# A change to a kernel

A Trainium2 kernel in raw Bass. Each change is traced through the code before it is run; then its result is given, and at the end why.

## The inputs

From the reference program:

~~~python
kernel_name = 'mk_flamingo_gated_d2_seqx_r8_9332f6'
~~~

The reference program's inputs, by name, type and shape:

~~~text
x: float32 [16, 128, 128]
ctx_512: float32 [16, 77, 64]
g_xattn: float32 [2]
g_ffn: float32 [2]
L0_xattn_Wq: float32 [128, 128]
L0_xattn_Wkv: float32 [256, 64]
L0_xattn_Wo: float32 [128, 128]
L0_ffn_gate_w: float32 [128, 8]
L0_ffn_w1: float32 [8, 128, 512]
L0_ffn_w2: float32 [8, 512, 128]
L1_xattn_Wq: float32 [128, 128]
L1_xattn_bq: float32 [128]
L1_xattn_Wk: float32 [64, 128]
L1_xattn_bk: float32 [128]
L1_xattn_Wv: float32 [64, 128]
L1_xattn_bv: float32 [128]
L1_xattn_Wo: float32 [128, 128]
L1_xattn_bo: float32 [128]
L1_ffn_Wr: float32 [8, 128]
L1_ffn_br: float32 [8]
L1_ffn_W1: float32 [8, 512, 128]
L1_ffn_b1: float32 [8, 512]
L1_ffn_W2: float32 [8, 128, 512]
L1_ffn_b2: float32 [8, 128]
L1_ffn_gamma: float32 [128]
L1_ffn_beta: float32 [128]
~~~

## The kernel

This version passes the check below. Parts that the changes do not touch are left out, as marked.

~~~python
from contextlib import ExitStack
import concourse.bass as bass
from concourse import mybir
F32 = mybir.dt.float32
I32 = mybir.dt.int32
U32 = mybir.dt.uint32
BF16 = mybir.dt.bfloat16
ALU = mybir.AluOpType
ACT = mybir.ActivationFunctionType
AX = mybir.AxisListType
P = 128
B = 16
D = 128
T = 128
KL = 77
C = 64
H = 16
HD = D // H
E = 8
F = 512
FC = F // P
EPS = 1e-5
SCALE = HD ** -0.5
NTOK = B * T
NPAIR = 2 * NTOK
REGION = P + NTOK
ROW = D + 2
NT = 39
UN = 4
VW = 18
VB = H * VW
VPAD = 32 - VW
G = 4
DEEP = 9
L_GROUPS = ((0, 2), (2, 6), (6, 10), (10, 14), (14, 16))
class Step:
    def __init__(self, c, i=None):
        self.c, self.i = c, i
    def back(self, n):
        return Step(self.c - n, self.i)
    def at(self, mult, add=0):
        v = self.c * mult + add
        return v if self.i is None else self.i * (UN * mult) + v
    def lap(self, n, mult, add=0):
        v = (self.c // n) * mult + add
        return v if self.i is None else self.i * (UN // n * mult) + v
    def slot(self, n):
        return self.c % n
class Stage:
    def __init__(self, sem, n, every=1, base=0):
        self.sem, self.n, self.every, self.base = sem, n, every, base
    def wait(self, eng, b, k=None):
        v = b.lap(self.every, self.n, self.base + (self.n if k is None else k))
        if not isinstance(v, int) or v > self.base:
            eng.wait_ge(self.sem, v)
class Ring:
    def __init__(self, sems, per, n=0):
        self.sems, self.per = sems, per
        self.done = [per * len(range(r, n, UN)) for r in range(UN)]
    def __getitem__(self, r):
        return self.sems[r]
    def wait(self, eng, b):
        r = b.slot(UN)
        v = b.lap(UN, self.per, self.per + self.done[r])
        if not isinstance(v, int) or v > self.done[r]:
            eng.wait_ge(self.sems[r], v)
def pipeline(eng, n, lead, deep, step):
    trips = (n - lead) // UN
    for s in range(lead):
        step(Step(s))
    with eng.Fori(0, trips) as i:
        for u in range(UN):
            step(Step(lead + u, i))
    for s in range(lead + trips * UN, n + deep):
        step(Step(s))
def build(nc, a, out):
    ctx = ExitStack()
    with ctx:
        def sb(name, shape, dt=F32):
            return ctx.enter_context(nc.sbuf_tensor(name, shape, dt))
        def sem(name):
            return ctx.enter_context(nc.semaphore(name))
# ... lines 83 to 85 left out
        wa2 = sb("wa2", [P, E * F])
# ... lines 87 to 90 left out
        kz = sb("kz", [P, G, B * KL])
# ... lines 92 to 95 left out
        def part(user, p, n, dt=F32):
            words = n if dt == F32 else n // 2
            o = taken[user]
            taken[user] += words
            assert o + words <= 5300
            ap = room[0:p, o:o + words]
            return ap if dt == F32 else ap.bitcast(dt)
# ... lines 103 to 151 left out
        t_ec = sb("t_ec", [P, NT])
# ... lines 153 to 156 left out
        xgT = [part("experts", P, P) for r in range(2)]
        w1s = [part("experts", P, F) for r in range(2)]
        hidT = [part("experts", P, FC * P) for r in range(2)]
        o_sb = [part("experts", P, D) for r in range(UN)]
# ... lines 161 to 173 left out
        onesb = sb("onesb", [P, P], BF16)
# ... lines 175 to 189 left out
        zero_row = sb("zero_row", [P, ROW])
# ... lines 191 to 203 left out
        bo_row = sb("bo_row", [1, D])
        bq = sb("bq", [P, 1])
        bqs = sb("bqs", [P, 1])
        gam = sb("gam", [P, D])
        bet = sb("bet", [P, D])
        b1_in = sb("b1_in", [32, P])
        b1_res = part("experts", 32, P)
        b1_p = sb("b1_p", [32, 3, P], BF16)
        biases = kz[:, :, :].rearrange("p j n -> p (j n)").bitcast(BF16)
        b1x = biases[0:3 * FC, 0:E * F]
        oh12 = sb("oh12", [3 * FC, FC, P], BF16)
        b2_in = sb("b2_in", [E, D])
        b2_res = part("experts", E, D)
        b2_p = sb("b2_p", [E, 3, D], BF16)
        b2r = biases[0:3, E * F:2 * E * F]
        bank = [ctx.enter_context(nc.psum_tensor(f"bank{i}", [P, 512], F32)) for i in range(8)]
        xg_dram = nc.dram_tensor("xg_rows", [E * REGION, ROW], F32, kind="Internal").ap()
        o_dram = [nc.dram_tensor(f"o_rows{l}", [NPAIR + NT * P, D], F32, kind="Internal").ap() for l in range(2)]
        ld = {k: sem("ld_" + k) for k in
              ("x0", "x1", "x2", "x3", "ctx", "w0", "g0", "w1", "wa1", "wa2", "wb1", "wb2", "bias")}
        phase = sem("phase")
# ... lines 225 to 229 left out
        def tell(eng, name):
            eng.sem_inc(told[name], 1)
        def hear(eng, name):
            eng.wait_ge(told[name], 1)
        counts = {e: 0 for e in own}
        def linker(eng, name):
            def link(ins):
                counts[name] += 1
                ins.then_inc(own[name], 1)
                eng.wait_ge(own[name], counts[name])
            return link
        ONE = dict(cmb=2, ln1=2, rs1=3, xn=1, t1=1, c1=1, q=1, qe=1, sc=4, mx=4, mp=2, mt=1, mtc=1, st=4, ex=4,
                   pv=4, od=1, ot=1, rc=2, nt=1, ns=1, wo=1, x2=1,
                   xt=1, xtc=1, id=3, wc=1, m1=1, act=1, m2=1, oc=1)
        PAIR = dict(f1=4, rs2=2, f2=2, t2=1, c2=1, lg=1, f3=9, ew=1, rk=1, f4=9)
        both = {k: sem(f"s_{k}") for k in ONE | PAIR}
        per_tile = ("xt", "xtc", "id", "wc", "m1", "act", "m2", "oc")
        layers = [
            {k: Stage(both[k], n, 1, l * n * (NT if k in per_tile else 0 if k == "cmb" else B)) for k, n in ONE.items()}
            | {k: Stage(both[k], n, 2, l * n * (B // 2)) for k, n in PAIR.items()}
# ... lines 250 to 254 left out
        def rings(name, per, n):
            sems = [sem(f"{name}{r}") for r in range(UN)]
            return [Ring(sems, per, l * n) for l in range(2)]
# ... lines 258 to 260 left out
        s_sc = [sem(f"s_sc{r}") for r in range(2)]
        SC_LAYER = 64 * B // 4
        block = ctx.enter_context(nc.Block())
        def end_phase(eng):
            eng.drain().then_inc(phase, 1)
        def apart(eng):
            eng.nop(nofuse=True)
        def seq(b):
            return slice(b.c * D, (b.c + 1) * D)
        def live(b):
            return 0 <= b.c < B
        def steps(step):
            for s in range(B + DEEP):
                step(Step(s))
        def by_group(ap, o):
            return ap[:, :].rearrange("p (g r) -> p g r", g=G)[:, :, o:o + G]
        def live_pair(b):
            return b.c % 2 == 1 and live(b)
        def row(v):
            return v.rearrange("(o d) -> o d", o=1)
        LATE = [
            (wq[1][:, :], a["L1_xattn_Wq"]), (w_nat[:, 2, :], a["L1_xattn_Wo"]),
            (wk[1][0:C, :], a["L1_xattn_Wk"]), (wk[1][C:C + 1, :], row(a["L1_xattn_bk"])),
            (wv[1][0:C, :], a["L1_xattn_Wv"]), (wv[1][C:C + 1, :], row(a["L1_xattn_bv"])),
            (wr_nat[:, :], a["L1_ffn_Wr"]), (bo_row[:, :], row(a["L1_xattn_bo"])),
            (bq[:, :], a["L1_xattn_bq"].rearrange("(d o) -> d o", o=1)),
            (br[:, :], a["L1_ffn_br"].partition_broadcast(P)),
            (gam[:, :], a["L1_ffn_gamma"].partition_broadcast(P)),
            (bet[:, :], a["L1_ffn_beta"].partition_broadcast(P)),
            *[(b1_in[E * g:E * (g + 1), :], a["L1_ffn_b1"][:, g * P:(g + 1) * P]) for g in range(FC)], (b2_in[:, :], a["L1_ffn_b2"]),
        ]
        w_turned, w_copied = sem("w_turned"), sem("w_copied")
        def tile_live(t):
            return t.i is not None or 0 <= t.c < NT
        @block.sync
        def _(sp):
            def load(dst, src, key):
                sp.dma_start(dst, src).then_inc(ld[key], 16)
            load(ctx_nat[:, :, :], a["ctx_512"].rearrange("b k c -> k b c"), "ctx")
            load(wkv_nat[:, :, :], a["L0_xattn_Wkv"].rearrange("(s o) c -> o s c", s=2), "w0")
# ... lines 301 to 309 left out
            def load_rest():
                load(wa1[:, :].rearrange("p (e f) -> p e f", e=E), a["L0_ffn_w1"].rearrange("e d f -> d e f"), "wa1")
                load(wa2[:, :].rearrange("p (e c d) -> p e c d", e=E, c=FC),
                     a["L0_ffn_w2"].rearrange("e (c p) d -> p e c d", p=P), "wa2")
                with nc.allow_non_contiguous_dma(reason="two biases of 128 numbers, reordered"):
                    for dst, src in LATE:
                        load(dst, src, "w1")
                load(wb1[:, :].rearrange("p (e c d) -> p e c d", e=E, c=FC),
                     a["L1_ffn_W1"].rearrange("e (c p) d -> p e c d", p=P), "wb1")
                load(wb2[:, :].rearrange("p (e f) -> p e f", e=E), a["L1_ffn_W2"].rearrange("e d f -> d e f"), "wb2")
            def attention():
                S = layers[1]
                for c in range(B):
                    s = Step(c)
                    S["cmb"].wait(sp, s.back(UN))
                    for k in range(2):
                        sp.dma_start(ob[s.slot(UN)][:, k, :], o_dram[0][k * NTOK + c * T:k * NTOK + (c + 1) * T, :])\
                            .then_inc(s_ob[s.slot(UN)], 16)
            def load_tiles(l):
                S = layers[l]
                hear(sp, f"tiles{l}")
                for r in range(2):
                    sp.wait_ge(s_sc[r], 64 + SC_LAYER * (l + 1))
                row = sp.alloc_register(f"row{l}")
                def tile(t):
                    S["xt"].wait(sp, t.back(UN))
                    apart(sp)
                    S["id"].wait(sp, t.back(UN))
                    apart(sp)
                    sp.reg_load(row, r_row[0:1, bass.ds(t.at(1), 1)])
                    r = sp.snap(row, min_val=0, max_val=E * REGION - P)
                    sp.dma_start(xg[t.slot(UN)][:, :], xg_dram[bass.ds(r, P), :]).then_inc(s_xg[l][t.slot(UN)], 16)
                pipeline(sp, NT, UN, 0, tile)
            load_rest()
            load_tiles(0)
            sp.wait_ge(phase, 8)
            attention()
            hear(sp, "late")
            layers[1]["ex"].wait(sp, Step(B - 1))
            for i in range(3):
                for c in range(FC):
                    n = 3 * c + i
                    load(b1x[n:n + 1, :].rearrange("p (e f) -> p e f", e=E)[:, :, 0:P],
                         b1_p[E * c:E * (c + 1), i, :], "bias")
                load(b2r[i:i + 1, :].rearrange("p (e f) -> p e f", e=E)[:, :, 0:D], b2_p[:, i, :], "bias")
            load_tiles(1)
            sp.wait_ge(phase, 16)
            def pair_rows(k, g):
                return o_dram[1][k * NTOK + 4 * g * T:k * NTOK + 4 * (g + 1) * T, :].rearrange("(b p) d -> p b d", b=4)
            for g in range(4):
                for k in range(2):
# ... lines 361 to 366 left out
        def _(pool):
            link = linker(pool, "pool")
            def fill(out_, pattern, base, mult, keep=ALU.not_equal, value=1.0):
                link(pool.affine_select(out=out_, in_=out_, compare_op=keep, fill=value, base=base,
                                        pattern=pattern, channel_multiplier=mult))
            def iota(out_, pattern, base, mult):
                pool.iota(out_, pattern=pattern, base=base, channel_multiplier=mult,
                          allow_small_or_imprecise_dtypes=True).then_inc(own["pool"], 1)
                counts["pool"] += 1
            link(pool.memset(ident[:, :], 0.0))
# ... lines 377 to 399 left out
                link(pool.memset(mxp[r][:, :], 0.0))
            link(pool.memset(one_row[:, :], 1.0))
            link(pool.memset(wide[:, :], 1.0))
            link(pool.memset(tri[:, :], 1.0))
            fill(tri[:, :], [[1, P]], 0, -1, ALU.is_gt, 0.0)
            link(pool.memset(onesb[:, :], 1.0))
            link(pool.memset(oh12[:, :, :], 1.0))
            fill(oh12[:, :, :], [[-3, FC], [0, P]], 0, 1, ALU.is_ge, 0.0)
            fill(oh12[:, :, :], [[3, FC], [0, P]], 2, -1, ALU.is_ge, 0.0)
            for e in range(E):
                pool.dma_start(xg_dram[e * REGION:e * REGION + P, :], zero_row[:, :]).then_inc(s_sc[e % 2], 16)
            link(pool.memset(lt8[:, :, :], 1.0))
            fill(lt8[:, :, :], [[1, E], [-1, E]], 0, 0, ALU.is_ge, 0.0)
            iota(iota8[:, :], [[1, E]], 0, 0)
            iota(regoff[:, :], [[REGION, E]], P, 0)
            iota(iota16[:, :], [[P, B]], 0, 0)
            iota(iotat[:, :], [[1, NT]], 0, 0)
# ... lines 417 to 421 left out
            tell(pool, "consts")
            def rsqrt(stage_, b, out_, tmp, var, exp_):
                apart(pool)
                pool.tensor_scalar(tmp, var, EPS, None, ALU.add).then_inc(stage_.sem, 1)
                stage_.wait(pool, b, 1)
                pool.tensor_tensor(out_, tmp, exp_, ALU.pow).then_inc(stage_.sem, 1)
            def attention(l):
                S = layers[l]
                def scatter(b, j, ks=(0, 1)):
                    at = b.c - 1 + j
                    for k in ks:
                        pool.indirect_dma_start(
                            out=xg_dram, in_=xfa[:, at, :], in_offset=None,
                            out_offset=bass.IndirectOffsetOnAxis(ap=slots[:, at, k:k + 1], axis=0),
                        ).then_inc(s_sc[b.c // 2 % 2], 16)
                def step(s):
                    b2, b6, b8, b9 = (s.back(n) for n in (2, 6, 8, 9))
                    if live_pair(b6):
                        S["f1"].wait(pool, b6)
                        rsqrt(S["rs2"], b6, frs[:, :, 1], frs[:, :, 0], fmv[:, :, 1], mhalf[:, 0:2])
                        S["rs2"].wait(pool, b6)
                        for j in range(2):
                            pool.tensor_scalar(xfa[:, b6.c - 1 + j, 0:D], x[:, seq(b6.back(1 - j))], fmv[:, j, 0:1],
                                               frs[:, j, 1:2], ALU.subtract, ALU.mult).then_inc(S["f2"].sem, 1)
                    if live(s):
                        r, rs = s.slot(2), S["rs1"]
                        S["ln1"].wait(pool, s)
                        S["xn"].wait(pool, s.back(2))
                        rsqrt(rs, s, rstd[r][:, 1:2], rstd[r][:, 0:1], mv[r][:, 1:2], mhalf[:, 0:1])
                        rs.wait(pool, s, 2)
                        pool.tensor_scalar(rstd[r][:, 2:3], mv[r][:, 0:1], -1.0, rstd[r][:, 1:2], ALU.mult, ALU.mult)\
                            .then_inc(rs.sem, 1)
                    if live(b2):
                        r = b2.slot(2)
                        hi = by_group(mxp[r], 0)
                        lo = by_group(mxp[r], G)
                        m = mx[r][:, :].rearrange("p (i j) -> p i j", i=G)
                        S["mx"].wait(pool, b2)
                        S["mt"].wait(pool, b2.back(2))
                        pool.tensor_copy(hi, m).then_inc(S["mp"].sem, 1)
                        S["mp"].wait(pool, b2, 1)
                        pool.tensor_tensor(lo, m, hi, ALU.subtract).then_inc(S["mp"].sem, 1)
                    if live_pair(b8):
                        S["f4"].wait(pool, b8, 4)
                        S["f2"].wait(pool, b8)
                        scatter(b8, 0, (0,))
                        if b8.c == B - 1:
                            scatter(b8, 0, (1,))
                            scatter(b8, 1)
                    if live_pair(b9) and b9.c < B - 1:
                        scatter(b9, 0, (1,))
                        scatter(b9, 1)
                return step
            def scatter_tiles(l):
                S = layers[l]
                def tile(t):
                    S["oc"].wait(pool, t)
                    S["id"].wait(pool, t)
                    apart(pool)
                    pool.indirect_dma_start(
                        out=o_dram[l], in_=o_sb[t.slot(UN)][:, :], in_offset=None,
                        out_offset=bass.IndirectOffsetOnAxis(ap=ids[t.slot(UN)][:, :], axis=0),
                    ).then_inc(s_os[l][t.slot(UN)], 16)
# ... lines 485 to 494 left out
            def finish(b):
                pool.wait_ge(l_nrm, b + 1)
                pool.tensor_tensor(nrm[:, b, :], nrm[:, b, :], gam[:, :], ALU.mult).then_inc(l_gam, 1)
                pool.wait_ge(l_gam, b + 1)
                pool.tensor_tensor(res[:, b, :], nrm[:, b, :], x[:, b * D:(b + 1) * D], ALU.add).then_inc(l_res, 1)
# ... lines 500 to 515 left out
        def _(pe):
            link = linker(pe, "pe")
            def mm(out_, lhsT, rhs, start=True, stop=True):
                return pe.matmul(out_, lhsT, rhs, start=start, stop=stop)
            def tr(out_, in_, n, idn=ident):
                return pe.transpose(out_, in_, idn[0:n, 0:n])
            def set_up(l):
                if l == 0:
                    hear(pe, "ident")
                    pe.wait_ge(ld["w0"], 16 * 3)
                    tr(bank[0][:, 0:P], w_nat[:, 0, :], P)
                    tr(bank[0][0:C, P:2 * P], wkv_nat[:, 0, :], P)
                    link(tr(bank[0][0:C, 2 * P:3 * P], wkv_nat[:, 1, :], P))
                    tell(pe, "wT")
                    pe.wait_ge(ld["ctx"], 16)
                    for b in range(B):
                        ins = tr(bank[2 + b // 6][0:C, b % 6 * KL:(b % 6 + 1) * KL], ctx_nat[:, b, :], KL)
                    link(ins)
                    tell(pe, "ctxT")
                    hear(pe, "w")
                    hear(pe, "rows")
                    hear(pe, "ctxS")
                    k0, v_banks = 5, (2, 3, 4, 0)
                else:
                    pe.wait_ge(ld["w1"], 16 * len(LATE))
                    S = layers[0]
                    S["x2"].wait(pe, Step(B - 1))
                    k0, v_banks = 0, (3, 4, 5, 6)
                    tr(bank[0][:, 464:464 + E], wr_nat[:, :], E)
                    mm(bank[2][:, 308:308 + D], perm_id[:, :], w_nat[:, 2, :])
                for g in range(3):
                    n = min(6, B - 6 * g) * KL
                    ins = mm(bank[k0 + g][:, 0:n], wk[l][:, :], ctxT[:, 6 * g * KL:6 * g * KL + n])
                link(ins)
                tell(pe, f"k{l}")
                if l == 0:
                    hear(pe, "perm")
                    link(tr(bank[1][:, 0:P], wo_perm[:, :], P))
                    tell(pe, "woT")
                for b in range(B):
                    ins = mm(bank[v_banks[b // 4]][0:KL, b % 4 * D:(b % 4 + 1) * D], ctxT[:, b * KL:(b + 1) * KL], wv[l][:, :])
                link(ins)
                tell(pe, f"v{l}")
            def attention(l):
                S = layers[l]
                def scores_for_max(b, gs):
                    S["qe"].wait(pe, b)
                    if b.c == 0 and 0 in gs:
                        hear(pe, f"kzd{l}")
                        hear(pe, f"kza{l}")
                    for g in gs:
                        S["ex"].wait(pe, b.back(1), g + 1)
                        rows32 = slice(32 * g, 32 * g + 32)
                        mm(bank[g][:, 0:G * KL], q_s[b.slot(2)][rows32, :],
                           kz[rows32, :, b.c * KL:(b.c + 1) * KL]).then_inc(S["sc"].sem, 1)
                def keep_clock(n):
                    for _ in range(n):
                        mm(bank[5][:, 2 * T:4 * T], identb[:, :], wide[:, :])
                def scores(b, js):
                    for j in js:
                        for g in range(G):
                            if j == 0:
                                S["mx"].wait(pe, b, g + 1)
                            rows32 = slice(32 * g, 32 * g + 32)
                            mm(bank[g][0:KL, j * T:(j + 1) * T], kz[rows32, j, b.c * KL:(b.c + 1) * KL],
                               q_s[b.slot(2)][rows32, :], j == 0, False)
                def less_max(b):
                    S["mtc"].wait(pe, b)
                    for j in range(G):
                        for g in range(G):
                            rows32 = slice(32 * g, 32 * g + 32)
                            ins = mm(bank[g][0:KL, j * T:(j + 1) * T], less[rows32, j, :], mxs[rows32, :],
                                     False, j == G - 1)
                            if j == G - 1:
                                ins.then_inc(S["st"].sem, 1)
# ... lines 591 to 603 left out
                def step(s):
# ... lines 605 to 631 left out
                        tr(bank[4][:, 0:P], xn[b1.slot(2)][:, :], P).then_inc(S["t1"].sem, 1)
# ... lines 633 to 656 left out
                        ins.then_inc(S["t2"].sem, 1)
                    if live_pair(b7):
# ... lines 659 to 663 left out
                        mm(r1, onesb[:, :], mb[:, 0, :], False, False)
                        mm(r1, onesb[:, :], cum[:, :], False, True).then_inc(S["rk"].sem, 1)
                return step
            def experts(l):
                S = layers[l]
                e_reg = [pe.alloc_register(f"expert{l}_{k}") for k in range(UN)]
                def load_expert(t):
                    apart(pe)
                    pe.reg_load(e_reg[t.slot(UN)], r_exp[0:1, bass.ds(t.at(1), 1)])
                def expert_of(t):
                    return pe.snap(e_reg[t.slot(UN)], min_val=0, max_val=(E - 1) * F)
                def step(s):
                    t1, t2 = s.back(1), s.back(2)
                    if tile_live(s):
                        s_xg[l].wait(pe, s)
                        S["xtc"].wait(pe, s.back(1))
                        tr(bank[0][:, 0:P], xg[s.slot(UN)][:, 0:D], P).then_inc(S["xt"].sem, 1)
                        load_expert(s)
                    if tile_live(t1):
                        S["xtc"].wait(pe, t1)
                        S["act"].wait(pe, t1.back(2))
                        bk = bank[1 + t1.slot(2)]
                        if l == 1:
                            mm(bk[:, :], b1x[:, bass.ds(expert_of(t1), P)],
                               oh12[:, :, :].rearrange("p c n -> p (c n)"), True, False)
                        S["wc"].wait(pe, t1)
                        for c in range(FC):
                            ins = mm(bk[:, c * P:(c + 1) * P], w1s[t1.slot(2)][:, c * P:(c + 1) * P],
                                     xgT[t1.slot(2)][:, :], l == 0, l == 0 or c == FC - 1)
                        ins.then_inc(S["m1"].sem, 1)
                    if tile_live(t2):
                        S["act"].wait(pe, t2)
                        S["oc"].wait(pe, t2.back(2))
                        bk, e2 = bank[5 + t2.slot(2)], expert_of(t2)
                        if l == 1:
                            mm(bk[:, 0:D], onesb[0:3, :], b2r[:, bass.ds(e2, D)], True, False)
                        for c in range(FC):
                            ins = mm(bk[:, 0:D], hidT[t2.slot(2)][:, c * P:(c + 1) * P],
                                     wa2[:, bass.ds(e2 + c * D, D)], l == 0 and c == 0, c == FC - 1)
                        ins.then_inc(S["m2"].sem, 1)
                return step
            set_up(0)
            hear(pe, "woS")
            hear(pe, "consts")
            pe.wait_ge(ld["g0"], 16 * 3)
            for l in range(2):
                S = layers[l]
# ... lines 711 to 714 left out
                if l == 0:
                    set_up(1)
                    pe.wait_ge(ld["wa1"], 16)
                    pe.wait_ge(ld["wa2"], 16)
                else:
                    pe.wait_ge(ld["wb1"], 16)
                    pe.wait_ge(ld["wb2"], 16)
                    for g in range(2 * E):
                        src = (wb1 if g < E else wb2)[:, g % E * F:(g % E + 1) * F]
                        if g >= 4:
                            pe.wait_ge(w_copied, g - 3)
                        for c in range(FC):
                            ins = tr(bank[g % 4][:, c * P:(c + 1) * P], src[:, c * P:(c + 1) * P], P)
                        ins.then_inc(w_turned, 1)
                end_phase(pe)
                pe.wait_ge(phase, 4 + 8 * l)
                if l == 1:
                    pe.wait_ge(ld["bias"], 16 * (3 * FC + 3))
                pipeline(pe, NT, 8, 2, experts(l))
                end_phase(pe)
                pe.wait_ge(phase, 8 + 8 * l)
        @block.scalar
        def _(act):
            link = linker(act, "act")
            def copy(out_, in_):
                return act.activation(out_, in_, ACT.Copy)
            def heads(l, c, g, src):
                return copy(v_h[:, 4 * c:4 * c + 4, G * g:G * g + G, HD * (g % 2):HD * (g % 2) + HD],
                            src.rearrange("p (b g j d) -> p g b j d", b=4, g=G, j=G)[:, g])
            def set_up(l):
                if l == 0:
                    hear(act, "ctxT")
                    for g in range(3):
                        n = min(6, B - 6 * g) * KL
                        link(copy(ctxT[0:C, 6 * g * KL:6 * g * KL + n], bank[2 + g][0:C, 0:n]))
                    tell(act, "ctxS")
                    hear(act, "perm")
                    act.wait_ge(ld["g0"], 16 * 3)
                    link(act.activation(tg[:, :], g_in[:, :], ACT.Tanh))
                    tell(act, "tg")
                    chunks, k0, v_banks = (1,), 5, (2, 3, 4, 0)
                else:
                    chunks, k0, v_banks = (0, 1, 2), 0, (3, 4, 5, 6)
                hear(act, f"k{l}")
                for g in chunks:
                    n = min(6, B - 6 * g) * KL
                    for j in range(G):
                        link(act.activation(kz[:, j, 6 * g * KL:6 * g * KL + n], bank[k0 + g][:, 0:n], ACT.Identity,
                                            scale=mask[:, j:j + 1], bias=zero_row[:, 0:1]))
                if l == 0:
                    hear(act, "woT")
                    link(copy(wo[0][:, :], bank[1][:, 0:P]))
                    tell(act, "woS")
                else:
                    link(copy(gate[1][:, :], bank[0][:, 464:464 + E]))
                    link(copy(wo[1][:, :], bank[2][:, 308:308 + D]))
                tell(act, f"kza{l}")
                hear(act, f"v{l}")
                if l == 0:
                    hear(act, "vz")
                for c in range(2):
                    for g in range(G):
                        link(heads(l, c, g, bank[v_banks[c]][0:KL, :]))
                tell(act, f"va{l}")
            def attention(l):
                S = layers[l]
                def exps(b, g):
                    S["st"].wait(act, b, g + 1)
                    S["pv"].wait(act, b.back(2), g + 1)
                    act.activation(probs[b.slot(2)][g][:, :], bank[g][0:KL, :], ACT.Exp).then_inc(S["ex"].sem, 1)
                def step(s):
                    b1, b3, b4, b5, b6, b7 = (s.back(n) for n in (1, 3, 4, 5, 6, 7))
                    if live(b3):
                        S["mt"].wait(act, b3)
                        S["st"].wait(act, b3.back(1))
                        copy(mxs[:, :], bank[4][:, 2 * P:2 * P + T // 2].bitcast(BF16)).then_inc(S["mtc"].sem, 1)
                    if live(b3):
                        exps(b3, 0)
                    if live(b5):
                        S["nt"].wait(act, b5)
                        S["wo"].wait(act, b5.back(1))
                        copy(ons[:, :], bank[6][:, 2 * P:3 * P]).then_inc(S["ns"].sem, 1)
                    if live(b3):
                        exps(b3, 1)
                    if live(b1):
                        S["t1"].wait(act, b1)
                        S["q"].wait(act, b1.back(1))
                        copy(xnT[:, :], bank[4][:, 0:P]).then_inc(S["c1"].sem, 1)
                    if live(b3):
                        exps(b3, 2)
                        exps(b3, 3)
                    if live(b1):
                        S["q"].wait(act, b1)
                        S["st"].wait(act, b1.back(2))
                        if l == 0:
                            ins = act.activation(q_s[b1.slot(2)][:, :], bank[4][:, P:2 * P], ACT.Copy, scale=SCALE)
                        else:
                            ins = act.activation(q_s[b1.slot(2)][:, :], bank[4][:, P:2 * P], ACT.Identity,
                                                 scale=SCALE, bias=bqs[:, :])
                        ins.then_inc(S["qe"].sem, 1)
                    if live_pair(b7):
                        S["f3"].wait(act, b7, 9)
                        act.activation(gexp[:, :], gap[:, :], ACT.Exp).then_inc(S["ew"].sem, 1)
                    if live(b4):
                        S["pv"].wait(act, b4)
                        S["ot"].wait(act, b4.back(1))
                        copy(od[:, :], bank[5][:, 0:2 * T]).then_inc(S["od"].sem, 1)
                    if live(s):
                        S["rs1"].wait(act, s)
                        S["t1"].wait(act, s.back(2))
                        r = s.slot(2)
                        act.activation(xn[r][:, :], x[:, seq(s)], ACT.Identity, scale=rstd[r][:, 1:2],
                                       bias=rstd[r][:, 2:3]).then_inc(S["xn"].sem, 1)
                    if live_pair(b6):
                        S["t2"].wait(act, b6)
                        S["lg"].wait(act, b6.back(2))
                        copy(xfT[:, :], bank[7][:, 0:2 * P]).then_inc(S["c2"].sem, 1)
                return step
            def experts(l):
                S = layers[l]
                func = ACT.Gelu_apprx_tanh if l == 0 else ACT.Relu
                def step(s):
                    if tile_live(s):
                        S["xt"].wait(act, s)
                        S["m1"].wait(act, s.back(2))
                        copy(xgT[s.slot(2)][:, :], bank[0][:, 0:P]).then_inc(S["xtc"].sem, 1)
                    t = s.back(1)
                    if tile_live(t):
                        S["m1"].wait(act, t)
                        S["m2"].wait(act, t.back(2))
                        act.activation(hidT[t.slot(2)][:, :], bank[1 + t.slot(2)][:, :], func).then_inc(S["act"].sem, 1)
                return step
            set_up(0)
            hear(act, "consts")
            for l in range(2):
                if l == 1:
                    hear(act, "late")
# ... lines 852 to 854 left out
                else:
                    for g in range(2 * E):
                        act.wait_ge(w_turned, g + 1)
                        dst = (wa1 if g < E else wa2)[:, g % E * F:(g % E + 1) * F]
                        copy(dst, bank[g % 4][:, :]).then_inc(w_copied, 1)
                end_phase(act)
                act.wait_ge(phase, 4 + 8 * l)
# ... lines 862 to 864 left out
            for n, (lo, hi) in enumerate(L_GROUPS):
                act.wait_ge(l_rs, 4 * n + 4)
                for b in range(lo, hi):
                    act.activation(nrm[:, b, :], mix[:, b, :], ACT.Identity, scale=lrs[:, 1, b:b + 1],
                                   bias=lrs[:, 3, b:b + 1]).then_inc(l_nrm, 1)
        @block.vector
        def _(_dve):
            dve = nc.vector
            link = linker(dve, "dve")
            def bc3(ap, n):
                return ap.unsqueeze(1).to_broadcast([P, n, ap.shape[1]])
            def inner(ap, n):
                return ap.unsqueeze(2).to_broadcast([P, ap.shape[1], n])
            def split3(out_, f, r):
                link(dve.tensor_copy(out_[:, 0, :], f))
                link(dve.tensor_tensor(r, f, out_[:, 0, :], ALU.subtract))
                link(dve.tensor_copy(out_[:, 1, :], r))
                link(dve.tensor_tensor(out_[:, 2, :], r, out_[:, 1, :], ALU.subtract))
            def order_heads(dst, src):
                for k in range(2):
                    link(dve.tensor_copy(dst.rearrange("p (k i c d) -> p k c i d", k=2, i=4, c=2)[:, k],
                                         src.rearrange("p (k c i d) -> p k c i d", k=2, i=4, c=2)[:, k]))
            def heads(c, g, src):
                return dve.tensor_copy(v_h[:, 4 * c:4 * c + 4, G * g:G * g + G, HD * (g % 2):HD * (g % 2) + HD],
                                       src.rearrange("p (b g j d) -> p g b j d", b=4, g=G, j=G)[:, g])
            def set_up(l):
                if l == 0:
                    link(dve.memset(wk[0][C:C + 1, :], 0.0))
                    link(dve.memset(wv[0][C:C + 1, :], 0.0))
                    hear(dve, "wT")
                    link(dve.tensor_copy(wk[0][0:C, :], bank[0][0:C, P:2 * P]))
                    link(dve.tensor_copy(wq[0][:, :], bank[0][:, 0:P]))
                    link(dve.tensor_copy(wv[0][0:C, :], bank[0][0:C, 2 * P:3 * P]))
                    tell(dve, "w")
                    order_heads(wo_perm[:, :], w_nat[:, 1, :])
                    hear(dve, "rows")
                    link(dve.tensor_reduce(mask[:, :], rows[:, :, :], AX.X, ALU.max))
                    order_heads(perm_id[:, :], ident[:, :])
                    tell(dve, "perm")
                    hear(dve, "k0")
                    for g in (0, 2):
                        n = min(6, B - 6 * g) * KL
                        for j in range(G):
                            link(dve.tensor_scalar(kz[:, j, 6 * g * KL:6 * g * KL + n], bank[5 + g][:, 0:n],
                                                   mask[:, j:j + 1], None, ALU.mult))
                    tell(dve, "kzd0")
                    v_banks = (2, 3, 4, 0)
                    hear(dve, "vz")
                else:
                    tell(dve, "kzd1")
                    v_banks = (3, 4, 5, 6)
                hear(dve, f"v{l}")
                for c in range(2, 4):
                    for g in range(G):
                        link(heads(c, g, bank[v_banks[c]][0:KL, :]))
                tell(dve, f"vd{l}")
            def late():
                link(dve.tensor_scalar(bqs[:, :], bq[:, :], SCALE, None, ALU.mult))
                split3(b1_p, b1_in[:, :], b1_res[:, :])
                split3(b2_p, b2_in[:, :], b2_res[:, :])
                link(dve.tensor_scalar(gam[:, :], gam[:, :], tg[:, 3:4], None, ALU.mult))
                link(dve.tensor_scalar(bet[:, :], bet[:, :], tg[:, 3:4], None, ALU.mult))
                tell(dve, "late")
            def norm_stats(stage_, b, src, st_, mv_, k0):
                apart(dve)
                dve.bn_stats(st_, src).then_inc(stage_.sem, 1)
                stage_.wait(dve, b, k0 + 1)
                apart(dve)
                dve.bn_aggr(mv_, st_).then_inc(stage_.sem, 1)
            def attention(l):
                S = layers[l]
                def step(s):
                    b2, b5, b7, b8 = (s.back(n) for n in (2, 5, 7, 8))
                    if live(s):
                        if l == 1:
                            cm = S["cmb"]
                            s_ob.wait(dve, s)
                            for k in range(2):
                                if k:
                                    cm.wait(dve, s, 1)
                                dve.scalar_tensor_tensor(x[:, seq(s)], ob[s.slot(UN)][:, k, :],
                                                         w01g[:, 2 * s.c + k:2 * s.c + k + 1], x[:, seq(s)],
                                                         ALU.mult, ALU.add).then_inc(cm.sem, 1)
                            cm.wait(dve, s, 2)
                        elif s.c % 4 == 0:
# ... lines 950 to 1012 left out
                    def maxima(gs):
                        r = b2.slot(2)
                        S["mp"].wait(dve, b2.back(2))
                        for g in gs:
                            S["sc"].wait(dve, b2, g + 1)
                            dve.tensor_reduce(mx[r][:, G * g:G * g + G],
                                              bank[g][:, 0:G * KL].rearrange("p (j k) -> p j k", j=G),
                                              AX.X, ALU.max).then_inc(S["mx"].sem, 1)
# ... lines 1021 to 1040 left out
                def total(out_, in_):
                    link(dve.tensor_reduce(out_, in_, AX.X, ALU.add))
# ... lines 1043 to 1062 left out
                link(ts(r_row[:, :], t_row[:, :], float(P), None, ALU.add))
                link(ts(r_exp[:, :], t_ec[:, :], float(F), None, ALU.mult))
                link(dve.scalar_tensor_tensor(t_valid[:, :], t_rel[:, :], iotap[:, :], t_j[:, :], ALU.add, ALU.is_ge))
                link(tt(t_alt[:, :], t_valid[:, :], altbase[:, :], ALU.mult))
                link(tt(t_alt[:, :], altbase[:, :], t_alt[:, :], ALU.subtract))
                tell(dve, f"tiles{l}")
            def experts(l):
                S = layers[l]
                w_reg = [dve.alloc_register(f"w_expert{l}_{k}") for k in range(UN)]
                def step(s):
                    if tile_live(s):
                        dve.reg_load(w_reg[s.slot(UN)], r_exp[0:1, bass.ds(s.at(1), 1)])
                        e = dve.snap(w_reg[s.slot(UN)], min_val=0, max_val=(E - 1) * F)
                        S["m1"].wait(dve, s.back(2))
                        apart(dve)
                        dve.tensor_copy(w1s[s.slot(2)][:, :], wa1[:, bass.ds(e, F)]).then_inc(S["wc"].sem, 1)
                    t = s.back(1)
                    if tile_live(t):
                        r, idt = t.slot(UN), S["id"]
                        s_xg[l].wait(dve, t)
                        b = t.back(UN)
                        s_os[l].wait(dve, b)
                        one = bass.ds(t.at(1), 1)
                        dve.tensor_scalar(idf[:, 0:1], xg[r][:, D + 1:D + 2], t_e[:, one], float(NTOK),
                                          ALU.not_equal, ALU.mult).then_inc(idt.sem, 1)
                        idt.wait(dve, t, 1)
                        dve.tensor_tensor(idf[:, 1:2], idf[:, 0:1], xg[r][:, D:D + 1], ALU.add).then_inc(idt.sem, 1)
                        idt.wait(dve, t, 2)
                        dve.tensor_scalar(ids[r][:, :], idf[:, 1:2], t_valid[:, one], t_alt[:, one],
                                          ALU.mult, ALU.add).then_inc(idt.sem, 1)
                    t = s.back(2)
                    if tile_live(t):
                        S["m2"].wait(dve, t)
                        b = t.back(UN)
                        s_os[l].wait(dve, b)
                        dve.tensor_copy(o_sb[t.slot(UN)][:, :], bank[5 + t.slot(2)][:, 0:D]).then_inc(S["oc"].sem, 1)
                return step
            set_up(0)
            hear(dve, "consts")
            hear(dve, "tg")
            for l in range(2):
                link(dve.memset(cum[:, :], 0.0))
# ... lines 1105 to 1107 left out
                S = layers[l]
                S["f4"].wait(dve, Step(B - 1))
                S["x2"].wait(dve, Step(B - 1))
                route(l)
                if l == 0:
                    set_up(1)
                end_phase(dve)
                dve.wait_ge(phase, 4 + 8 * l)
                pipeline(dve, NT, 8, 2, experts(l))
                end_phase(dve)
                if l == 0:
                    dve.wait_ge(ld["w1"], 16 * len(LATE))
                    late()
                else:
                    xv = x[:, :].rearrange("p (b d) -> p b d", b=B)
# ... lines 1123 to 1125 left out
            for b in range(B + 1):
                if b < B:
                    dve.wait_ge(l_row[b // 4], 32)
                    dve.scalar_tensor_tensor(mix[:, b, :], obx[:, 0, b, :], w01[:, 2 * b:2 * b + 1],
                                             xfa[:, b, 0:D], ALU.mult, ALU.add).then_inc(l_sum, 1)
                if b >= 1:
                    dve.wait_ge(l_sum, 3 * b)
                    dve.bn_aggr(lmv[:, b - 1, :], lst[:, (b - 1) % 2, :]).then_inc(l_mv, 1)
                if b < B:
                    dve.wait_ge(l_sum, 3 * b + 1)
                    dve.scalar_tensor_tensor(mix[:, b, :], obx[:, 1, b, :], w01[:, 2 * b + 1:2 * b + 2],
                                             mix[:, b, :], ALU.mult, ALU.add).then_inc(l_sum, 1)
                    dve.wait_ge(l_sum, 3 * b + 2)
                    dve.bn_stats(lst[:, b % 2, :], mix[:, b, :]).then_inc(l_sum, 1)
NAMES = ["x", "ctx_512", "g_xattn", "g_ffn", "L0_xattn_Wq", "L0_xattn_Wkv", "L0_xattn_Wo", "L0_ffn_gate_w", "L0_ffn_w1",
# ... lines 1141 to 1143 left out
def kernel(**inputs):
# ... lines 1145 to 1150 left out
    for name in NAMES:
        v = _np.ascontiguousarray(inputs[name])
        arrays[f"in_{name}"] = v
        args[name] = nc.dram_tensor(f"in_{name}", v.shape, _mybir.dt.from_np(v.dtype), kind="ExternalInput").ap()
    out = nc.dram_tensor("out_0", (B, T, D), _mybir.dt.float32, kind="ExternalOutput").ap()
# ... lines 1156 to 1159 left out
~~~

## The check

Each version is built for the chip and then run in the instruction-level simulator with its race detector on. The run must end, and the outputs must be finite and agree with the reference within bounds. A version can fail by a data race, a semaphore race, a deadlock, NaN or inf, wrong values, a read of memory that it has not written, or a refusal by the build. The simulator fills memory that was never written with NaN and refuses most reads of bytes that still belong to an earlier tile.

## Change 1, to the kernel above

~~~diff
--- before.py
+++ after.py
@@ -207,15 +207,9 @@
         gam = sb("gam", [P, D])
         bet = sb("bet", [P, D])
         b1_in = sb("b1_in", [32, P])
-        b1_res = part("experts", 32, P)
-        b1_p = sb("b1_p", [32, 3, P], BF16)
-        biases = kz[:, :, :].rearrange("p j n -> p (j n)").bitcast(BF16)
-        b1x = biases[0:3 * FC, 0:E * F]
-        oh12 = sb("oh12", [3 * FC, FC, P], BF16)
-        b2_in = sb("b2_in", [E, D])
-        b2_res = part("experts", E, D)
-        b2_p = sb("b2_p", [E, 3, D], BF16)
-        b2r = biases[0:3, E * F:2 * E * F]
+        b1_cols = sb("b1_cols", [P, FC * E])
+        b2_rows = kz[:, :, :].rearrange("p j n -> p (j n)")[:, 0:E * F]
+        r_col = sb("r_col", [P, NT], I32)
         bank = [ctx.enter_context(nc.psum_tensor(f"bank{i}", [P, 512], F32)) for i in range(8)]
         xg_dram = nc.dram_tensor("xg_rows", [E * REGION, ROW], F32, kind="Internal").ap()
         o_dram = [nc.dram_tensor(f"o_rows{l}", [NPAIR + NT * P, D], F32, kind="Internal").ap() for l in range(2)]
@@ -240,7 +234,7 @@
             return link
         ONE = dict(cmb=2, ln1=2, rs1=3, xn=1, t1=1, c1=1, q=1, qe=1, sc=4, mx=4, mp=2, mt=1, mtc=1, st=4, ex=4,
                    pv=4, od=1, ot=1, rc=2, nt=1, ns=1, wo=1, x2=1,
-                   xt=1, xtc=1, id=3, wc=1, m1=1, act=1, m2=1, oc=1)
+                   xt=1, xtc=1, id=3, wc=1, m1=1, act=FC, m2=1, oc=1)
         PAIR = dict(f1=4, rs2=2, f2=2, t2=1, c2=1, lg=1, f3=9, ew=1, rk=1, f4=9)
         both = {k: sem(f"s_{k}") for k in ONE | PAIR}
         per_tile = ("xt", "xtc", "id", "wc", "m1", "act", "m2", "oc")
@@ -287,7 +281,7 @@
             (br[:, :], a["L1_ffn_br"].partition_broadcast(P)),
             (gam[:, :], a["L1_ffn_gamma"].partition_broadcast(P)),
             (bet[:, :], a["L1_ffn_beta"].partition_broadcast(P)),
-            *[(b1_in[E * g:E * (g + 1), :], a["L1_ffn_b1"][:, g * P:(g + 1) * P]) for g in range(FC)], (b2_in[:, :], a["L1_ffn_b2"]),
+            (b1_in[:, :], a["L1_ffn_b1"].rearrange("e (c p) -> (e c) p", p=P)),
         ]
         w_turned, w_copied = sem("w_turned"), sem("w_copied")
         def tile_live(t):
@@ -346,12 +340,7 @@
             attention()
             hear(sp, "late")
             layers[1]["ex"].wait(sp, Step(B - 1))
-            for i in range(3):
-                for c in range(FC):
-                    n = 3 * c + i
-                    load(b1x[n:n + 1, :].rearrange("p (e f) -> p e f", e=E)[:, :, 0:P],
-                         b1_p[E * c:E * (c + 1), i, :], "bias")
-                load(b2r[i:i + 1, :].rearrange("p (e f) -> p e f", e=E)[:, :, 0:D], b2_p[:, i, :], "bias")
+            load(b2_rows.rearrange("p (e f) -> p e f", e=E)[:, :, 0:D], a["L1_ffn_b2"].partition_broadcast(P), "bias")
             load_tiles(1)
             sp.wait_ge(phase, 16)
             def pair_rows(k, g):
@@ -403,11 +392,6 @@
             link(pool.memset(tri[:, :], 1.0))
             fill(tri[:, :], [[1, P]], 0, -1, ALU.is_gt, 0.0)
             link(pool.memset(onesb[:, :], 1.0))
-            link(pool.memset(oh12[:, :, :], 1.0))
-            fill(oh12[:, :, :], [[-3, FC], [0, P]], 0, 1, ALU.is_ge, 0.0)
-            fill(oh12[:, :, :], [[3, FC], [0, P]], 2, -1, ALU.is_ge, 0.0)
-            for e in range(E):
-                pool.dma_start(xg_dram[e * REGION:e * REGION + P, :], zero_row[:, :]).then_inc(s_sc[e % 2], 16)
             link(pool.memset(lt8[:, :, :], 1.0))
             fill(lt8[:, :, :], [[1, E], [-1, E]], 0, 0, ALU.is_ge, 0.0)
             iota(iota8[:, :], [[1, E]], 0, 0)
@@ -542,6 +526,7 @@
                     S["x2"].wait(pe, Step(B - 1))
                     k0, v_banks = 0, (3, 4, 5, 6)
                     tr(bank[0][:, 464:464 + E], wr_nat[:, :], E)
+                    tr(bank[0][:, 472:472 + FC * E], b1_in[:, :], FC * E)
                     mm(bank[2][:, 308:308 + D], perm_id[:, :], w_nat[:, 2, :])
                 for g in range(3):
                     n = min(6, B - 6 * g) * KL
@@ -683,23 +668,18 @@
                         S["xtc"].wait(pe, t1)
                         S["act"].wait(pe, t1.back(2))
                         bk = bank[1 + t1.slot(2)]
-                        if l == 1:
-                            mm(bk[:, :], b1x[:, bass.ds(expert_of(t1), P)],
-                               oh12[:, :, :].rearrange("p c n -> p (c n)"), True, False)
                         S["wc"].wait(pe, t1)
                         for c in range(FC):
                             ins = mm(bk[:, c * P:(c + 1) * P], w1s[t1.slot(2)][:, c * P:(c + 1) * P],
-                                     xgT[t1.slot(2)][:, :], l == 0, l == 0 or c == FC - 1)
+                                     xgT[t1.slot(2)][:, :])
                         ins.then_inc(S["m1"].sem, 1)
                     if tile_live(t2):
-                        S["act"].wait(pe, t2)
                         S["oc"].wait(pe, t2.back(2))
                         bk, e2 = bank[5 + t2.slot(2)], expert_of(t2)
-                        if l == 1:
-                            mm(bk[:, 0:D], onesb[0:3, :], b2r[:, bass.ds(e2, D)], True, False)
                         for c in range(FC):
+                            S["act"].wait(pe, t2, c + 1)
                             ins = mm(bk[:, 0:D], hidT[t2.slot(2)][:, c * P:(c + 1) * P],
-                                     wa2[:, bass.ds(e2 + c * D, D)], l == 0 and c == 0, c == FC - 1)
+                                     wa2[:, bass.ds(e2 + c * D, D)], c == 0, c == FC - 1)
                         ins.then_inc(S["m2"].sem, 1)
                 return step
             set_up(0)
@@ -728,8 +708,6 @@
                         ins.then_inc(w_turned, 1)
                 end_phase(pe)
                 pe.wait_ge(phase, 4 + 8 * l)
-                if l == 1:
-                    pe.wait_ge(ld["bias"], 16 * (3 * FC + 3))
                 pipeline(pe, NT, 8, 2, experts(l))
                 end_phase(pe)
                 pe.wait_ge(phase, 8 + 8 * l)
@@ -767,6 +745,7 @@
                     tell(act, "woS")
                 else:
                     link(copy(gate[1][:, :], bank[0][:, 464:464 + E]))
+                    link(copy(b1_cols[:, :], bank[0][:, 472:472 + FC * E]))
                     link(copy(wo[1][:, :], bank[2][:, 308:308 + D]))
                 tell(act, f"kza{l}")
                 hear(act, f"v{l}")
@@ -833,6 +812,7 @@
             def experts(l):
                 S = layers[l]
                 func = ACT.Gelu_apprx_tanh if l == 0 else ACT.Relu
+                c_reg = [act.alloc_register(f"column{l}_{k}") for k in range(UN)]
                 def step(s):
                     if tile_live(s):
                         S["xt"].wait(act, s)
@@ -842,7 +822,15 @@
                     if tile_live(t):
                         S["m1"].wait(act, t)
                         S["m2"].wait(act, t.back(2))
-                        act.activation(hidT[t.slot(2)][:, :], bank[1 + t.slot(2)][:, :], func).then_inc(S["act"].sem, 1)
+                        bk, hid = bank[1 + t.slot(2)], hidT[t.slot(2)]
+                        if l == 0:
+                            act.activation(hid[:, :], bk[:, :], func).then_inc(S["act"].sem, FC)
+                        else:
+                            act.reg_load(c_reg[t.slot(UN)], r_col[0:1, bass.ds(t.at(1), 1)])
+                            e4 = act.snap(c_reg[t.slot(UN)], min_val=0, max_val=(E - 1) * FC)
+                            for c in range(FC):
+                                act.activation(hid[:, c * P:(c + 1) * P], bk[:, c * P:(c + 1) * P], func,
+                                               bias=b1_cols[:, bass.ds(e4 + c, 1)]).then_inc(S["act"].sem, 1)
                 return step
             set_up(0)
             hear(act, "consts")
@@ -875,11 +863,6 @@
                 return ap.unsqueeze(1).to_broadcast([P, n, ap.shape[1]])
             def inner(ap, n):
                 return ap.unsqueeze(2).to_broadcast([P, ap.shape[1], n])
-            def split3(out_, f, r):
-                link(dve.tensor_copy(out_[:, 0, :], f))
-                link(dve.tensor_tensor(r, f, out_[:, 0, :], ALU.subtract))
-                link(dve.tensor_copy(out_[:, 1, :], r))
-                link(dve.tensor_tensor(out_[:, 2, :], r, out_[:, 1, :], ALU.subtract))
             def order_heads(dst, src):
                 for k in range(2):
                     link(dve.tensor_copy(dst.rearrange("p (k i c d) -> p k c i d", k=2, i=4, c=2)[:, k],
@@ -920,8 +903,6 @@
                 tell(dve, f"vd{l}")
             def late():
                 link(dve.tensor_scalar(bqs[:, :], bq[:, :], SCALE, None, ALU.mult))
-                split3(b1_p, b1_in[:, :], b1_res[:, :])
-                split3(b2_p, b2_in[:, :], b2_res[:, :])
                 link(dve.tensor_scalar(gam[:, :], gam[:, :], tg[:, 3:4], None, ALU.mult))
                 link(dve.tensor_scalar(bet[:, :], bet[:, :], tg[:, 3:4], None, ALU.mult))
                 tell(dve, "late")
@@ -1066,6 +1047,8 @@
                 link(tt(t_alt[:, :], t_valid[:, :], altbase[:, :], ALU.mult))
                 link(tt(t_alt[:, :], altbase[:, :], t_alt[:, :], ALU.subtract))
                 tell(dve, f"tiles{l}")
+                if l == 1:
+                    link(ts(r_col[:, :], t_ec[:, :], float(FC), None, ALU.mult))
             def experts(l):
                 S = layers[l]
                 w_reg = [dve.alloc_register(f"w_expert{l}_{k}") for k in range(UN)]
@@ -1095,7 +1078,13 @@
                         S["m2"].wait(dve, t)
                         b = t.back(UN)
                         s_os[l].wait(dve, b)
-                        dve.tensor_copy(o_sb[t.slot(UN)][:, :], bank[5 + t.slot(2)][:, 0:D]).then_inc(S["oc"].sem, 1)
+                        o, src = o_sb[t.slot(UN)][:, :], bank[5 + t.slot(2)][:, 0:D]
+                        if l == 0:
+                            ins = dve.tensor_copy(o, src)
+                        else:
+                            e = dve.snap(w_reg[t.slot(UN)], min_val=0, max_val=(E - 1) * F)
+                            ins = dve.tensor_tensor(o, src, b2_rows[:, bass.ds(e, D)], ALU.add)
+                        ins.then_inc(S["oc"].sem, 1)
                 return step
             set_up(0)
             hear(dve, "consts")
@@ -1113,6 +1102,8 @@
                     set_up(1)
                 end_phase(dve)
                 dve.wait_ge(phase, 4 + 8 * l)
+                if l == 1:
+                    dve.wait_ge(ld["bias"], 16)
                 pipeline(dve, NT, 8, 2, experts(l))
                 end_phase(dve)
                 if l == 0:
~~~

### Trace

1. The diff, hunk by hunk.
 - Buffers: `b1_res`, `b1_p`, `biases`, `b1x`, `oh12`, `b2_in`, `b2_res`, `b2_p` and `b2r` go. `b1_cols` [P, 32], `b2_rows` (a float32 view of `kz`, 4096 columns) and `r_col` [P, 39] int32 come.
 - `ONE`: `act` goes from 1 to FC = 4 per tile.
 - `LATE`: five entries become one load of `b1_in`.
 - SP: fifteen "bias" loads become one broadcast load into `b2_rows`.
 - Pool: the memset and two fills of `oh12` go, and so does the loop of eight `dma_start` from `zero_row` into `xg_dram`, with its increments on `s_sc[e % 2]`.
 - PE `set_up(1)`: a transpose of `b1_in` into `bank[0]` columns 472 to 503.
 - PE experts: bias matmuls go, start flags become plain, and `act` is waited on per chunk. The "bias" wait goes.
 - ACT: a copy into `b1_cols`, then per-chunk activations with a register-held bias column.
 - DVE: `split3` and its calls go, `r_col` is written, a bias add replaces the copy for layer 1, and a "bias" wait is added.

2. New buffers. `kz` holds G * B * KL = 4 * 16 * 77 = 4928 float32 per partition, so the slice 0:4096 fits. The view is filled at e * 512 to e * 512 + 127 and read at `bass.ds(e, D)` with e a multiple of F, so only written columns are read. New space is 128 + 156 bytes per partition, against the removed `b1_p` (768), `oh12` (1024), `b2_in` (512) and `b2_p` (768). The footprint shrinks.

3. Does `act` with n = 4 still count? The stage base is l * 4 * 39, which is 156 for layer 1. Layer 0 increments by FC once per tile: tile 0 gives 4, tile 20 gives 84, tile 38 gives 156. PE waits `S["act"].wait(pe, t2, c + 1)`, so tile 0 waits 1, 2, 3, 4, all met by the one increment of 4. Layer 1 tile 0 reaches 157 to 160, chunk by chunk in ACT's program order. The Trainium skill lists compute increments as 1, and states no refusal of a larger one on an engine instruction. The counts agree.

4. `LATE` and `b1_in`. Rows are now ordered (e c), so row e * 4 + c holds chunk c of expert e. `pe.wait_ge(ld["w1"], 16 * len(LATE))` follows the shorter list by itself, and it stands before the transpose. The output covers columns 472 to 472 + 32 = 504, beside the gate transpose at 464 to 471 and the keys at 0 to 461, all inside 512. The transposed column is e * 4 + c.

5. Who writes `b1_cols` before ACT reads it? ACT copies it in `set_up(1)` after `hear(act, "k1")`, told by PE after `link(ins)` on a later matmul. The tensor engine page says matmuls complete in program order, so the transpose has landed. The read comes after phase 12, behind ACT's own drain. `r_col` is `t_ec` times 4, linked on DVE, and DVE's `end_phase` drain precedes phase 12. That read is ordered.

6. Does the `b2_rows` load overwrite live keys? `layers[1]["ex"].wait(sp, Step(B - 1))` demands the last exponentials, which stand behind the `st` matmuls and so behind the earlier matmuls that read `kz` on PE. DVE waits `ld["bias"]` at 16, one load, before its layer 1 pipeline. PE no longer reads that memory. The DVE add takes one PSUM and one SBUF input, which is legal. The load is ordered on both sides.

7. `w_reg` reuse. In `step(s)`, DVE loads slot s mod 4 and later snaps slot (s - 2) mod 4; slots differ, so tile t's register survives until the bias add. On PE, `expert_of(t2)` is unchanged. This holds for tile 8, a middle tile and tile 38.

8. PE start flags. Layer 1 chunks in the hidden matmul use defaults start=True, stop=True per chunk on separate columns. A later start clears the bits of the bank but not the data, by the PSUM page, and no chunk accumulates afterwards. The second product starts at c == 0. That is sound without the bias matmul.

9. The removed zeroing loop. It sat directly behind the `oh12` fills but did not use `oh12`. What went with it: eight DMAs, `e % 2` selecting the semaphore, hence four on each, adding 4 * 16 = 64 to `s_sc[0]` and 64 to `s_sc[1]`. Which waits counted those? `sp.wait_ge(s_sc[r], 64 + SC_LAYER * (l + 1))` is untouched in `load_tiles`.

10. The remaining increments by hand. `SC_LAYER = 64 * B // 4` = 64 * 16 // 4 = 256. The scatter increments `s_sc[b.c // 2 % 2]` by 16. Live pairs are b.c = 1, 3, 5, ..., 15, eight of them. Each pair issues j = 0 with k = 0, j = 0 with k = 1, and j = 1 with both, four scatters, 64 in all. The pair at b.c = 1 goes to semaphore 0, 3 to 1, 5 to 0, a middle pair 9 to 0, and the last, 15, to 1. Each semaphore gets four pairs, 256 for the layer.

11. The wait at layer 0 needs 64 + 256 = 320 on both. The printed increments now reach 256. Before the change they reached 64 + 256 = 320 exactly, so the constant was fully accounted for by the loop, with no room needed from elsewhere. Lines left out in Pool are not altered by the diff.

12. Can layer 1 scatters supply the missing 64? Pool's layer 1 attention comes after the layer 0 experts phase. SP, stuck in `load_tiles(0)`, never issues the loads into `xg` that increment `s_xg[0]`. PE's first tile executes `s_xg[l].wait(pe, s)`, needing a count from that load, and stops. ACT waits on `xt` from PE; DVE waits on `s_xg` too in `step` for tile 0. None of them reaches its second `end_phase`, so `phase` cannot reach 8, and `pe.wait_ge(phase, 8 + 8 * l)` is never passed. The layer 1 increments depend on the very wait they would have to satisfy. The cycle is closed.

13. The second effect of the removal: the first P rows of every expert region in `xg_dram` lose the zero write printed for them. Tile reads from such a row would return unwritten bytes. SP issues no such read before the wait in step 11, so this would come later.

14. Weighing. The bias rewrite holds in every place traced. The deleted zeroing loop takes 64 from each of two semaphores whose wait still asks for them; that is certain on every schedule and is met at the first `load_tiles(0)`, ahead of the unwritten `xg_dram` rows, which are only reached behind that wait. The forecast is that the run stops with SP waiting for 320 on `s_sc` at 256, and the other engines waiting behind it.

Verdict before the run: it deadlocks (chance of passing: 2 in 100).

### Result

The version deadlocked.

~~~text
DeadlockException: Deadlock detected!
simulate(): machine quiescent with 12 timeline(s) still parked — deadlock:
  Core 0: SP waits for PL, PL waits for DVE, DVE waits for SP.
  The program has branches, so an instruction said to be still to come may never run.
  Core 0: SP is stuck at I-83 (EventSemaphore, just before kernel.py:333): s_sc0 (Sem213) is 256 and must be >= 320. PL I-1197 (DMACopy, kernel.py:417) would add 16, but comes 122 instructions after I-964, where PL is stuck; 15 more instructions would add to it.
  Core 0: PL is stuck at I-964 (EventSemaphore, just before kernel.py:465): s_oc (Sem178) is 0 and must be >= 1. DVE I-9057 (TensorCopy, kernel.py:1083) would add 1, but comes 11 instructions after I-9035, where DVE is stuck; 29 more instructions would add to it.
  Core 0: DVE is stuck at I-9035 (TensorScalarPtr, kernel.py:1069): s_xg0 (Sem201) is 0 and must be >= 16. SP I-92 
~~~

## Trying a fix

Steps 9 to 12 found it. SP's line reports `s_sc0` at 256 against 320; the missing 64 are the deleted loop's four DMAs of 16. Pool's `s_oc` and DVE's `s_xg0` waits follow. The repair restores that loop, which also supplies step 13's zero rows.

~~~diff
--- before.py
+++ after.py
@@ -393,4 +393,6 @@
             fill(tri[:, :], [[1, P]], 0, -1, ALU.is_gt, 0.0)
             link(pool.memset(onesb[:, :], 1.0))
+            for e in range(E):
+                pool.dma_start(xg_dram[e * REGION:e * REGION + P, :], zero_row[:, :]).then_inc(s_sc[e % 2], 16)
             link(pool.memset(lt8[:, :, :], 1.0))
             fill(lt8[:, :, :], [[1, E], [-1, E]], 0, 0, ALU.is_ge, 0.0)
~~~

Each semaphore regains 64 before the scatters, so layer 0 ends at 320 and layer 1 at 576, as the waits ask. No space or register is added. The remaining risk is code that never ran behind the deadlock: register-held bias columns on ACT, the late snap of `w_reg` on DVE and the broadcast into `b2_rows`. Their counts and orderings hold on paper, so a pass is likely. Chance of passing: 90 in 100.

The patched version passed the check.

The pass confirms that the restored loop cures the fault: the supply that SP's wait counts is back, and the wait is unchanged. The patch adds no order beyond that before the change, and gives up only the loop's deletion, no part of the bias rewrite. The rewritten hunks passed together, so no single one is proven, and the patched version was not run on a chip. Lowering the constant 64 in SP's wait would supply the missing count as well, but it would leave the rows of step 13 without their zero write; that was not run.

## Why change 1 failed

A wait for at least a count can pass only if increments that do not themselves lie behind it reach that count. The rule comes from the code's arithmetic. Before the change, the constant 64 in SP's wait matched the zeroing loop exactly, and nothing was spare.

A chip would be harmed too (not run): a wait above every increment that can arrive does not pass, and the hang page of the Trainium skill names unsatisfiable semaphore waits as a usual cause of hangs.

The trace in hindsight. The forecast of a deadlock was right. Steps 9 to 12 decided it and hold. The message confirms the waits of SP and DVE in step 12's chain; it adds Pool as the link between them, which step 12 does not list.

The patched version's pass supports the bias rewrite of steps 2 to 8 as a whole, in the simulator. Step 13's second effect, the lost zero rows, is absent there because the loop is back; whether it would have failed by itself was not run.

To carry over. When a block is removed, list every semaphore increment in it and recount each wait on those semaphores, above all where the wait holds a bare constant such as the 64 here.
